# A change to a kernel

A Trainium2 kernel in raw Bass. Each change is traced through the code before it is run; then its result is given, and at the end why.

## The inputs

From the reference program:

~~~python
kernel_name = 'mk_gnn_resnorm_d4_gnn_r32_61b624'
~~~

The reference program's inputs, by name, type and shape:

~~~text
x: float32 [3125, 64]
src: int32 [100000]
dst: int32 [100000]
edge_attr_64: float32 [100000, 64]
edge_type_8: int32 [100000]
L0_gnn_W_self: float32 [64, 64]
L0_gnn_b_self: float32 [64]
L0_gnn_W: float32 [8, 64, 64]
L0_gnn_att_src: float32 [8, 64]
L0_gnn_att_dst: float32 [8, 64]
L0_gnn_bias: float32 [8, 64]
L1_gnn_weight1: float32 [64, 64]
L1_gnn_weight2: float32 [64, 64]
L2_gnn_W_msg: float32 [3, 64, 64]
L2_gnn_W_self: float32 [3, 64, 64]
L2_gnn_b: float32 [3, 64]
L3_gnn_u: float32 [16, 32]
L3_gnn_W1: float32 [128, 128]
L3_gnn_b1: float32 [128]
L3_gnn_W2: float32 [128, 128]
L3_gnn_b2: float32 [128]
L3_gnn_Wa: float32 [128, 224]
L3_gnn_ba: float32 [128]
L3_gnn_Wb: float32 [64, 128]
L3_gnn_bb: float32 [64]
~~~

## The kernel

This version passes the check below. Parts that the changes do not touch are left out, as marked.

~~~python
from contextlib import ExitStack
import concourse.bass as bass
from concourse import mybir
from concourse.alu_op_type import AluOpType as ALU
ACT = mybir.ActivationFunctionType
AX = mybir.AxisListType.X
F32 = mybir.dt.float32
BF16 = mybir.dt.bfloat16
F16 = mybir.dt.float16
I32 = mybir.dt.int32
U32 = mybir.dt.uint32
P = 128
N = 3125
E = 100000
D = 64
# ... lines 16 to 18 left out
NT = -(-N // P)
NP = NT * P
# ... lines 21 to 23 left out
GN = P // R
# ... lines 25 to 27 left out
NB0 = -(-((E + (NG - 1) * (P - 1)) // P + -(-(EP - E) // P)) // (2 * B)) * 2
# ... lines 29 to 39 left out
CW = 512
DC = -(-NP // CW)
RING = 6
AW = NT * GN
SW = AW + NT
SLOTS = NB0 * B + 1
PG = NP // GN
CG = CW // GN
HELD = 4
# ... lines 49 to 53 left out
class Steps:
    def __init__(self, eng, sem):
        self.eng, self.sem, self.n = eng, sem, 0
    def __call__(self, ins):
        self.n += 1
        ins.then_inc(self.sem, 1)
        self.eng.wait_ge(self.sem, self.n)
        return self.n
class Stage(ExitStack):
    def __init__(self, nc):
        super().__init__()
        self.nc, self.sems = nc, []
        self.callback(self.give_back)
    def give_back(self):
        self.nc.clear_and_free_semaphores(self.sems)
        self.nc.all_engine_barrier()
    def semaphore(self, name):
        self.sems.append(self.nc.alloc_semaphore(name=name))
        return self.sems[-1]
# ... lines 73 to 75 left out
        block = c.enter_context(nc.Block())
# ... lines 77 to 117 left out
        def sb(name, shape, dt=F32):
            return c.enter_context(nc.sbuf_tensor(name, shape, dt))
        def sem(name):
            return c.semaphore(name)
# ... lines 122 to 142 left out
        loaded, key_step, hot_ready, hist_ready = sem("loaded"), sem("key_step"), sem("hot_ready"), sem("hist_ready")
# ... lines 144 to 148 left out
        block = c.enter_context(nc.Block())
# ... lines 150 to 249 left out
        def sb(name, shape, dt=F32):
            return c.enter_context(nc.sbuf_tensor(name, shape, dt))
        def sem(name):
            return c.semaphore(name)
# ... lines 254 to 259 left out
        zeros = sb("zeros", [P, GW])
        ones = sb("ones", [P, GW])
        scrap = sb("scrap", [P, GW])
        group = sb("group", [P, 2, B])
# ... lines 264 to 268 left out
        part = sb("part", [P, 1])
        over = sb("over", [P, 4])
        loaded, step_sem, ready, written = sem("sched_loaded"), sem("sched_step"), sem("table_ready"), sem("table_written")
        block = c.enter_context(nc.Block())
# ... lines 273 to 342 left out
        def sb(name, shape, dt=F32):
            return c.enter_context(nc.sbuf_tensor(name, shape, dt))
        def sem(name):
            return c.semaphore(name)
# ... lines 347 to 364 left out
        loaded, watt_ps, watt_ready = sem("tables_loaded"), sem("watt_ps"), sem("watt_ready")
# ... lines 366 to 370 left out
        block = c.enter_context(nc.Block())
# ... lines 372 to 420 left out
        def _(act):
            for t in range(NT):
                act.wait_ge(h_ready, t + 1)
                if t >= 2:
                    act.wait_ge(row_written[t % 2], 16 * (t // 2))
                nc.scalar.copy(rows[:, t % 2, :, 0:D], h_ps[:, t % 2, :].rearrange("p (r f) -> p r f", r=R)).then_inc(h_copied, 1)
# ... lines 427 to 468 left out
        def sb(name, shape, dt=F32):
            return c.enter_context(nc.sbuf_tensor(f"gr_{name}", shape, dt))
        def sem(name):
            return c.semaphore(f"gr_{name}")
        iota_group = sb("iota_group", [P, GW])
        below = sb("below", [P, P], BF16)
# ... lines 475 to 482 left out
        before = c.enter_context(nc.psum_tensor("gr_before", [P, CW], F32))
        column = c.enter_context(nc.psum_tensor("gr_column", [P, CW], F32))
        copied, masks_ready, step_sem, hot_ready = sem("copied"), sem("masks_ready"), sem("step"), sem("hot_ready")
        counted, place_ready, loaded, placed = sem("counted"), sem("place_ready"), sem("loaded"), sem("placed")
        passed, skipped, tail_copied = sem("passed"), sem("skipped"), sem("tail_copied")
        block = c.enter_context(nc.Block())
# ... lines 489 to 528 left out
        def _(pe):
            with pe.If(disorder(mybir.EngineType.PE) > 0):
                pe.wait_ge(masks_ready, 3)
                with pe.Fori(0, EC) as j:
                    pe.wait_ge(hot_ready, j + 1)
                    pe.matmul(before[:, 0:GW], below[:], hot[:], start=True, stop=True)
                    pe.matmul(column[:, 0:GW], ones[:], hot[:], start=True, stop=True).then_inc(counted, 1)
            with pe.Else():
                pe.sem_inc(skipped, 1)
# ... lines 538 to 565 left out
        self.eng, self.sem, self.base, self.n = eng, sem, 0, 0
# ... lines 567 to 571 left out
    def wait(self, back=0):
        self.eng.wait_ge(self.sem, self.base + (self.n - back))
    def step(self, ins):
        self(ins)
        self.wait()
# ... lines 577 to 579 left out
    def __call__(self, per, more=0):
# ... lines 581 to 602 left out
        def sb(name, shape, dt=F32):
            return c.enter_context(nc.sbuf_tensor(f"at_{name}", shape, dt))
        def ps(name, shape, dt=F32):
            return c.enter_context(nc.psum_tensor(name, shape, dt))
        def sem(name):
            return c.semaphore(f"at_{name}")
# ... lines 609 to 634 left out
        sums = ps("sums_ps", [P, 2, CW])
        near = ps("near_ps", [P, 2, CW])
# ... lines 637 to 654 left out
        block = c.enter_context(nc.Block())
# ... lines 656 to 676 left out
            def step(n):
                if n.has(4):
                    load(n, 4)
                if n.it is not None and n.o == RING:
                    records(n.it, CR)
# ... lines 682 to 734 left out
            def keep(n, d, i):
                if i == 0 and n.after(2 - d):
                    act.wait_ge(count_written[(n.o + d) % 2], n.pairs(d) * 16)
                act.wait_ge(near_ready, n(B, d * B + i + 1))
                a.copy(count[:, (n.o + d) % 2, i, 0:AW], near[:, (n.o + d) % 2, 0:AW]).then_inc(count_ready, 1)
# ... lines 740 to 982 left out
        def sb(name, shape, dt=F32):
            return c.enter_context(nc.sbuf_tensor(name, shape, dt))
        def sem(name):
            return c.semaphore(name)
        inv = sb("inv", [P, NG - 1])
        w_self = sb("w_self", [D, D])
# ... lines 989 to 991 left out
        summed = sb("att_summed", [P, NT, D])
# ... lines 993 to 995 left out
        loaded, fin_step, scaled, self_ready = sem("fin_loaded"), sem("fin_step"), sem("fin_scaled"), sem("self_ready")
        group_ready, group_copied, cleared = sem("group_ready"), sem("group_copied"), sem("by_group_cleared")
        moved = [sem("moved0"), sem("moved1")]
        block = c.enter_context(nc.Block())
# ... lines 1000 to 1003 left out
        def _(sp):
            sp.dma_start(w_self[:], k.w_self0).then_inc(loaded, 16)
            sp.dma_start(biases[:], k.bias0).then_inc(loaded, 16)
            sp.wait_ge(cleared, 1)
            for i, (a, b) in enumerate(halves):
                sp.wait_ge(group_copied, b)
                for j in range(8):
                    sp.dma_start(summed[j * GN:(j + 1) * GN, a:b, :], by_group[:, a:b, j, :]).then_inc(moved[i], 16)
# ... lines 1012 to 1048 left out
        def _(act):
            act.wait_ge(cleared, 1)
            for t in range(NT):
                act.wait_ge(group_ready, t + 1)
                w = min(per, groups - t * per)
                nc.scalar.copy(by_group[:, t, 0:w, :], group_ps[0:GN, t % 3, 0:w * D].rearrange("p (j d) -> p j d", d=D)
                               ).then_inc(group_copied, 1)
def layernorm(nc, k, name, x_t=None, out=None, ahead=()):
    with Stage(nc) as c:
        def sb(n, shape, dt=F32):
            return c.enter_context(nc.sbuf_tensor(f"{name}_{n}", shape, dt))
        def sem(n):
            return c.semaphore(f"{name}_{n}")
# ... lines 1062 to 1065 left out
        turned = c.enter_context(nc.psum_tensor(f"{name}_turned", [P, 7, CW], F32))
        ln_step, var_ready, std_ready, normed, turned_ready, stored = (sem("step"), sem("var_ready"), sem("std_ready"),
                                                                       sem("normed"), sem("turned_ready"), sem("stored"))
        copied = sem("copied")
        block = c.enter_context(nc.Block())
# ... lines 1071 to 1094 left out
        def _(act):
            act.wait_ge(var_ready, 1)
            nc.scalar.activation(std[:], var[:], ACT.Sqrt, bias=k.eps[:, 0:1], scale=1.0 / D).then_inc(std_ready, 1)
            if x_t is not None:
                for q in range(0, 7, 2):
                    cols = min(CW, NP - q * CW)
                    act.wait_ge(turned_ready, min(4 * q + 4, NT))
                    nc.scalar.copy(x_t[:, q * CW:q * CW + cols], turned[0:D, q, 0:cols]).then_inc(std_ready, 1)
                act.wait_ge(std_ready, 5)
        if x_t is not None:
            @block.tensor
            def _(pe):
                for t in range(NT):
                    if t in (0, 13):
                        pe.wait_ge(normed, 1 if t == 0 else 2)
                    pe.transpose(turned[0:D, t // 4, (t % 4) * P:(t % 4 + 1) * P], k.x_n[:, t, :],
                                 k.ident[:]).then_inc(turned_ready, 1)
        if ahead:
            @block.sync
            def _(sp):
                for q in ahead:
                    load_chunk(nc, k, sp, q)
        if out is not None:
            @block.sync
            def _(sp):
                sp.wait_ge(normed, 2)
                full = N // P
                sp.dma_start(out[0:full * P, :].rearrange("(t p) d -> p t d", p=P), k.x_n[:, 0:full, :]).then_inc(stored, 16)
                sp.dma_start(out[full * P:N, :], k.x_n[0:N - full * P, full, :]).then_inc(stored, 16)
                sp.wait_ge(stored, 32)
def groups_of_chunk(q):
    return min(CG, PG - q * CG)
def load_chunk(nc, k, sp, q):
    for g in range(0, groups_of_chunk(q), 8):
        a, b = q * CG + g + 8, 8
        _, at = nc.values_load_multi_w_load_instructions(
            k.final_row[0:1, a:a + b], engines=[mybir.EngineType.SP],
            min_val=0, max_val=SLOTS - 1, skip_runtime_bounds_check_because="a visit, or the slot of zeros")
        for j in range(b):
            sp.dma_start(k.chunk[:, q % HELD, g + j:g + j + 1, :], k.slots[:, bass.ds(at[j], 1), 0:AW]
                         ).then_inc(k.chunk_loaded[q % HELD], 16)
def neighbour_sum(nc, k, layer, order):
    name = f"sum{layer}"
    order = list(order)
    degree = layer == 0
    fresh, taken = (AHEAD, 0) if degree else (HELD, HELD)
    with Stage(nc) as c:
        def sb(n, shape, dt=F32):
            return c.enter_context(nc.sbuf_tensor(f"{name}_{n}", shape, dt))
        def sem(n):
            return c.semaphore(f"{name}_{n}")
        S = 5
        M = D + 1 if degree else D
        rest = sb("rest", [P, NT, D])
        parts = sb("parts", [P, NT, 4, D], BF16)
        extra = sb("extra", [P, AW], F16)
        total = c.enter_context(nc.psum_tensor(f"{name}_total", [P, 6, CW], F32))
        extra_ps = c.enter_context(nc.psum_tensor(f"{name}_extra_ps", [P, CW], F32))
# ... lines 1153 to 1157 left out
        used, v_ready, summed, copied, folded = sem("used"), sem("v_ready"), sem("summed"), sem("copied"), sem("folded")
        upper_ready, lower_ready, fold_ready = sem("upper_ready"), sem("lower_ready"), sem("fold_ready")
        step_sem, deg_asked, root_ready = sem("step"), sem("deg_asked"), sem("root_ready")
        past_ready, edge_done = sem("past_ready"), sem("edge_done")
        past = sb("past", [P, CG, GN])
        past_edge = sb("past_edge", [P, GN])
        extra_loaded, extra_ready, extra_added, skipped = (sem("extra_loaded"), sem("extra_ready"), sem("extra_added"),
                                                           sem("skipped"))
        block = c.enter_context(nc.Block())
        cols = [min(CW, NP - q * CW) for q in range(DC)]
        due = {}
# ... lines 1169 to 1172 left out
        def heavy(engine):
            return nc.values_load_multi_w_load_instructions(
                k.heavy_i[0:1, 0:1], engines=[engine], min_val=0, max_val=1,
                skip_runtime_bounds_check_because="0 or 1")[1][0]
        @block.sync
        def _(sp):
# ... lines 1179 to 1183 left out
            def more(i, first):
                at = nc.values_load_multi_w_load_instructions(
                    k.start_row[0:1, bass.ds(i, 1), 2], engines=[mybir.EngineType.SP],
                    min_val=0, max_val=SLOTS - 1, skip_runtime_bounds_check_because="a visit, or the slot of zeros")[1][0]
                if not first:
                    sp.wait_ge(extra_ready, i)
                sp.dma_start(extra[:].unsqueeze(1), k.slots[:, bass.ds(at, 1), 0:AW]).then_inc(extra_loaded, 16)
# ... lines 1191 to 1197 left out
        def _(pe):
            def chunk_sums(i, q):
# ... lines 1200 to 1210 left out
                for t in range(NT):
                    if i == 0 and t % S == 0:
                        pe.wait_ge(v_ready, t // S + 1)
                    near = k.chunk[:, q % HELD, 0:wide[1], t * GN:(t + 1) * GN]
# ... lines 1215 to 1235 left out
            def more(i, first):
# ... lines 1237 to 1240 left out
                for t in range(NT):
                    near = extra[:, t * GN:(t + 1) * GN]
                    for j in range(2):
                        pe.matmul(extra_ps[0:D, 0:GN], parts[:, t, j, :], near, start=False, stop=False,
                                  skip_group_check=True)
# ... lines 1246 to 1267 left out
        def _(dve):
# ... lines 1269 to 1292 left out
            def without_past(i, q):
                n, rows = groups_of_chunk(q), M if degree else P
                now, g = sums_of(i, q), q * CG
                by = lambda a, b: k.minus_past[0:rows, g + a:g + b].unsqueeze(2).to_broadcast([rows, b - a, GN])
                grouped = lambda t: t.rearrange("p (g d) -> p g d", d=GN)
                at = k.agg_t[0:rows, q * CW:q * CW + cols[q]]
# ... lines 1299 to 1318 left out
                if edge is not None:
                    v.tensor_tensor(k.agg_t[0:rows, (q + 1) * CW:(q + 1) * CW + GN], sums_of(i - 1, q + 1)[:, 0:GN],
                                    past_edge[0:rows], ALU.add).then_inc(edge_done, 1)
                v.tensor_tensor(grouped(at[:, GN:]), grouped(now[:, GN:cols[q]]), past[0:rows, 1:n], ALU.add
                                ).then_inc(copied, 1)
            def past_count(i):
                n = 0
                for j in range(i + 1):
                    q, before = order[j], order[j - 1] if j else None
                    n += 1 + (q == 0 or before == q - 1) + (before == q + 1)
                return n
            if not degree:
                for i, q in enumerate(order):
                    dve.wait_ge(used, i + 1)
                    without_past(i, q)
            if degree:
                for i, q in enumerate(order):
                    dve.wait_ge(used, i + 1)
                    if i >= 2:
                        dve.wait_ge(folded, i - 1)
                    v.tensor_copy(lower[:, i % 2, 0:cols[q]], total[0:M, 2 + i % 2, 0:cols[q]]).then_inc(lower_ready, 1)
# ... lines 1340 to 1342 left out
                dve.wait_ge(folded, DC)
                without_past(DC - 1, order[-1])
            dve.wait_ge(copied, DC)
            dve.wait_ge(past_ready, past_count(DC - 1))
            if order[0] > order[-1]:
                dve.wait_ge(edge_done, DC - 1)
            def more(i, first):
                col = nc.values_load_multi_w_load_instructions(
                    k.start_row[0:1, bass.ds(i, 1), 3], engines=[mybir.EngineType.DVE],
                    min_val=0, max_val=NP - GN, skip_runtime_bounds_check_because="the first node of a group")[1][0]
                dve.wait_ge(extra_ready, i + 1)
                if not first:
                    dve.wait_ge(extra_added, i)
                at = k.agg_t[0:M, bass.ds(col, GN)]
                v.tensor_tensor(at, at, extra_ps[0:M, 0:GN], ALU.add).then_inc(extra_added, 1)
            with dve.If(heavy(mybir.EngineType.DVE) > 0):
                dve.wait_ge(copied, DC)
# ... lines 1360 to 1362 left out
                dve.wait_ge(extra_added, NB0)
            with dve.Else():
                dve.sem_inc(skipped, 1)
def turn_columns(pe, k, out_ps, src, rows, ready):
    for t in range(NT):
        pe.transpose(out_ps[:, t // 7, (t % 7) * rows:(t % 7 + 1) * rows], src[0:rows, t * P:(t + 1) * P],
                     k.ident[0:rows, 0:rows]).then_inc(ready, 1)
def degree_layer(nc, k):
    with Stage(nc) as c:
        def sb(n, shape, dt=F32):
            return c.enter_context(nc.sbuf_tensor(f"deg_{n}", shape, dt))
        def sem(n):
            return c.semaphore(f"deg_{n}")
        M = D + 1
# ... lines 1377 to 1381 left out
        turned = c.enter_context(nc.psum_tensor("deg_turned", [P, 7, CW], F32))
        zeroed, loaded, turned_ready, inner_ready = sem("zeroed"), sem("loaded"), sem("turned"), sem("inner_ready")
        prod_ready, prod_copied, back_ready, root_asked = (sem("prod_ready"), sem("prod_copied"), sem("back_ready"),
                                                           sem("root_asked"))
        step_sem, root_ready = sem("steps"), sem("root_ready")
        block = c.enter_context(nc.Block())
        cols = [min(CW, NP - q * CW) for q in range(DC)]
        @block.gpsimd
        def _(pool):
            nc.gpsimd.memset(w1[:], 0.0).then_inc(zeroed, 1)
            nc.gpsimd.memset(w2[:], 0.0).then_inc(zeroed, 1)
            pool.wait_ge(zeroed, 2)
            nc.gpsimd.memset(w1[D:M, D:M], 1.0).then_inc(zeroed, 1)
        @block.sync
        def _(sp):
            sp.wait_ge(zeroed, 2)
            sp.dma_start(w1[0:D, 0:D], k.w1_1).then_inc(loaded, 16)
            sp.dma_start(w2[:, 0:D], k.w1_2).then_inc(loaded, 16)
        @block.tensor
        def _(pe):
            for t in range(NT):
                pe.transpose(turned[0:D, t // 4, (t % 4) * P:(t % 4 + 1) * P], k.feat[:, t, :],
                             k.ident[:]).then_inc(turned_ready, 1)
            pe.wait_ge(loaded, 32)
            pe.wait_ge(zeroed, 3)
            for q in range(DC):
                pe.wait_ge(inner_ready, q + 1)
                pe.matmul(turned[0:M, q, 0:cols[q]], w1[:], k.agg_t[0:M, q * CW:q * CW + cols[q]], start=True, stop=False)
                pe.matmul(turned[0:M, q, 0:cols[q]], w2[:], inner[:, q * CW:q * CW + cols[q]], start=False,
                          stop=True).then_inc(prod_ready, 1)
            pe.wait_ge(prod_copied, DC)
            turn_columns(pe, k, turned, rst_t, M, back_ready)
        @block.scalar
        def _(act):
            for q in range(DC):
                act.wait_ge(prod_ready, q + 1)
                nc.scalar.copy(rst_t[:, q * CW:q * CW + cols[q]], turned[0:M, q, 0:cols[q]]).then_inc(prod_copied, 1)
            act.wait_ge(root_asked, 4)
            nc.scalar.activation(root[:], root[:], ACT.Sqrt).then_inc(root_ready, 1)
        @block.vector
        def _(dve):
            v = nc.vector
            step = Steps(dve, step_sem)
            for q in range(DC):
                dve.wait_ge(turned_ready, min(4 * q + 4, NT))
                v.tensor_tensor(inner[:, q * CW:q * CW + cols[q]], turned[0:D, q, 0:cols[q]],
                                k.agg_t[0:D, q * CW:q * CW + cols[q]], ALU.mult).then_inc(inner_ready, 1)
            for b in range(4):
                t0, t1 = 7 * b, min(7 * b + 7, NT)
                dve.wait_ge(back_ready, t1)
                part = turned[:, b, 0:(t1 - t0) * M].rearrange("p (t m) -> p t m", m=M)
                v.tensor_scalar(root[:, t0:t1], part[:, :, D], 1.0, None, ALU.max).then_inc(root_asked, 1)
            dve.wait_ge(root_ready, 1)
            step(v.reciprocal(root[:], root[:]))
            for b in range(4):
                t0, t1 = 7 * b, min(7 * b + 7, NT)
                part = turned[:, b, 0:(t1 - t0) * M].rearrange("p (t m) -> p t m", m=M)
# ... lines 1439 to 1499 stand in the diff
            return c.enter_context(nc.sbuf_tensor(f"et_{n}", shape, dt))
        def sem(n):
            return c.semaphore(f"et_{n}")
        w1a = sb("w1a", [D, H])
        rest = sb("rest", [P, 2, 4, H])
        b2 = sb("b2", [3, H])
        b2_part = sb("b2_part", [3, 3, H], BF16)
        b2_rest = sb("b2_rest", [3, H])
        b2_sum = sb("b2_sum", [3, H])
        tile_f = sb("tile_f", [P, NV])
        y_ps = c.enter_context(nc.psum_tensor("y_ps", [P, 7, CW], F32))
        loaded, y_ready, step_sem = sem("loaded"), sem("y_ready"), sem("step")
        block = c.enter_context(nc.Block())
        @block.sync
        def _(sp):
            sp.dma_start(w1a[:], k.w1a).then_inc(loaded, 16)
            sp.dma_start(b2[:], k.b2_rows).then_inc(loaded, 16)
            sp.dma_start(k.w1b[:], k.w1b_in).then_inc(loaded, 16)
            sp.dma_start(k.w2[:], k.w2_in).then_inc(loaded, 16)
            sp.dma_start(k.b1[:], k.b1_in).then_inc(loaded, 16)
            sp.dma_start(tile_f[:], k.visit_f[1, 1:1 + NV].partition_broadcast(P)).then_inc(loaded, 16)
            sp.dma_start(k.visit_row[:], k.visit_i[2:4, :].rearrange("(a i) c -> a i c", a=1)).then_inc(loaded, 16)
        @block.tensor
        def _(pe):
            pe.wait_ge(loaded, 112)
            for t in range(NT):
                pe.matmul(y_ps[:, t // 4, (t % 4) * H:(t % 4 + 1) * H], k.x_t[:, t * P:(t + 1) * P], w1a[:],
                          start=True, stop=True).then_inc(y_ready, 1)
        @block.vector
        def _(dve):
            v = nc.vector
            step = Steps(dve, step_sem)
            step(v.memset(k.y[:, NT:NT + 1], 0.0))
            for q in range(7):
                t0, t1 = 4 * q, min(4 * q + 4, NT)
                w = t1 - t0
                dve.wait_ge(y_ready, t1)
                src = y_ps[:, q, 0:w * H].rearrange("p (t h) -> p t h", h=H)
                step(v.tensor_copy(k.y[:, t0:t1, 0], src))
                step(v.tensor_tensor(rest[:, q % 2, 0:w], src, k.y[:, t0:t1, 0], ALU.subtract))
                step(v.tensor_copy(k.y[:, t0:t1, 1], rest[:, q % 2, 0:w]))
                step(v.tensor_tensor(k.y[:, t0:t1, 2], rest[:, q % 2, 0:w], k.y[:, t0:t1, 1], ALU.subtract))
# ... lines 1542 to 1544 left out
            step(v.tensor_tensor(b2_rest[:], b2[:], b2_part[:, 0], ALU.subtract))
            step(v.tensor_copy(b2_part[:, 1], b2_rest[:]))
            step(v.tensor_tensor(b2_part[:, 2], b2_rest[:], b2_part[:, 1], ALU.subtract))
            step(v.tensor_scalar(b2_sum[:], b2_part[:, 0], k.ident[0:3, 0:1], None, ALU.mult))
            for i in (1, 2):
                step(v.scalar_tensor_tensor(b2_sum[:], b2_part[:, i], k.ident[0:3, i:i + 1], b2_sum[:], ALU.mult, ALU.add))
# ... lines 1551 to 1553 left out
def edge_loop(nc, k):
    with Stage(nc) as c:
        def sb(n, shape, dt=F32):
            return c.enter_context(nc.sbuf_tensor(f"el_{n}", shape, dt))
        def ps(n, shape, dt=F32):
            return c.enter_context(nc.psum_tensor(f"el_{n}", shape, dt))
        def sem(n):
            return c.semaphore(f"el_{n}")
# ... lines 1562 to 1564 left out
        near = sb("near", [P, 2, B])
# ... lines 1566 to 1586 left out
        step_sem, ends_ready, miss_ready, miss_t_ready, hit_t_ready = (sem("step"), sem("ends_ready"), sem("miss_ready"),
# ... lines 1588 to 1593 left out
        block = c.enter_context(nc.Block())
# ... lines 1595 to 1597 left out
        def _(sp):
            def body(it, first):
                for s in range(2):
                    _, offs = nc.values_load_multi_w_load_instructions(
                        k.visit_row[0:1, 0, bass.ds(it * (2 * B) + s * B, B)], engines=[mybir.EngineType.SP],
                        min_val=0, max_val=EP, skip_runtime_bounds_check_because="clamped to the table's end")
# ... lines 1604 to 1606 left out
                    for u in range(B):
                        sp.dma_start(rec[:, s, u, :], k.attr[bass.ds(offs[u], P), :]).then_inc(rec_loaded[s], 16)
                        sp.dma_start(pair[:, s, u, :], k.meta[bass.ds(offs[u], P), 2:4]).then_inc(rec_loaded[s], 16)
# ... lines 1610 to 1630 left out
        def _(pe):
# ... lines 1632 to 1654 left out
            def tiles_of(m):
                return nc.values_load_multi_w_load_instructions(
                    k.visit_row[0:1, 1, bass.ds(m * B, B)], engines=[mybir.EngineType.PE],
                    min_val=0, max_val=NT, skip_runtime_bounds_check_because="clamped to the spare tile")[1]
# ... lines 1659 to 1691 left out
            def body(it, first, last):
                for j in range(4):
# ... lines 1694 to 1701 left out
                    if not (last and j == 3):
                        if h == 1:
                            tiles = state["next"] = tiles_of(it * 2 + (s + 1))
                        else:
                            tiles = state["now"] if s == 0 else state["next"]
# ... lines 1707 to 1711 left out
                state["now"] = tiles_of(it * 2)
# ... lines 1713 to 1832 left out
def node_update(nc, k):
    with Stage(nc) as c:
        def sb(n, shape, dt=F32):
            return c.enter_context(nc.sbuf_tensor(f"nu_{n}", shape, dt))
        def sem(n):
            return c.semaphore(f"nu_{n}")
        part = sb("part", [P, NACC, NT, H])
# ... lines 1840 to 1845 left out
        ps = c.enter_context(nc.psum_tensor("nu_ps", [P, 7, CW], F32))
        ps_u = c.enter_context(nc.psum_tensor("nu_ps_u", [P, CW], F32))
        loaded, w_loaded, step_sem, mean_ready, turned, u_ready, ba_ready = (
            sem("loaded"), sem("w_loaded"), sem("step"), sem("mean_ready"), sem("turned"), sem("u_ready"), sem("ba_ready"))
        mean_copied, z_ready, z_done, o_ready, o_done, back, pre_done = (
            sem("mean_copied"), sem("z_ready"), sem("z_done"), sem("o_ready"), sem("o_done"), sem("back"), sem("pre_done"))
        block = c.enter_context(nc.Block())
        cols = [min(CW, NP - q * CW) for q in range(DC)]
        @block.sync
        def _(sp):
            for a in range(NACC):
                sp.dma_start(part[:, a], k.sums_flat[a][0:NP, :].rearrange("(t p) h -> p t h", p=P)).then_inc(loaded, 16)
            for dst, src in ((wa_x, k.wa_x), (wa_m, k.wa_m), (wa_u, k.wa_u), (wb, k.wb), (ba, k.ba), (bb, k.bb), (u0, k.u0)):
                sp.dma_start(dst[:], src).then_inc(w_loaded, 16)
# ... lines 1860 to 1879 left out
        def _(act):
            act.wait_ge(ba_ready, 1)
            for q in range(DC):
                act.wait_ge(z_ready, q + 1)
                nc.scalar.activation(z[:, q * CW:q * CW + cols[q]], ps[:, q, 0:cols[q]], ACT.Relu,
                                     bias=ba_u[:, 0:1]).then_inc(z_done, 1)
            for q in range(DC):
                act.wait_ge(o_ready, q + 1)
                nc.scalar.activation(o_t[:, q * CW:q * CW + cols[q]], ps[0:D, q, 0:cols[q]], ACT.Identity,
                                     bias=bb[:, 0:1]).then_inc(o_done, 1)
        @block.vector
        def _(dve):
            v = nc.vector
            step = Steps(dve, step_sem)
# ... lines 1894 to 1902 left out
            for q in range(DC):
                dve.wait_ge(turned, min(4 * q + 4, NT))
                v.tensor_copy(mean_t[:, q * CW:q * CW + cols[q]], ps[:, q, 0:cols[q]]).then_inc(mean_copied, 1)
            for b in range(4):
                t0, t1 = 7 * b, min(7 * b + 7, NT)
                dve.wait_ge(back, t1)
                v.tensor_tensor(k.pre[:, t0:t1, :], k.x_n[:, t0:t1, :],
                                ps[:, b, 0:(t1 - t0) * D].rearrange("p (t m) -> p t m", m=D), ALU.add).then_inc(pre_done, 1)
# ... lines 1911 to 1913 left out
def gnn_stack_kernel(nc, x_rows, x_cols, src, dst, edge_type, edge_attr, w_cat, w_t, att_src, att_dst,
# ... lines 1915 to 1917 left out
    k.x_rows, k.x_cols, k.src, k.dst, k.type, k.edge_attr = x_rows, x_cols, src, dst, edge_type, edge_attr
    k.w_cat, k.w_t, k.att_src, k.att_dst = w_cat, w_t, att_src, att_dst
    k.w_self0, k.bias0, k.w1_1, k.w1_2 = w_self0, bias0, w1_1, w1_2
    k.w_msg, k.w_self2, k.bias2 = w_msg, w_self2, bias2
    k.w1a, k.w1b_in, k.w2_in, k.b1_in, k.b2_rows = w1a, w1b, w2, b1, b2_rows
    k.wa_x, k.wa_m, k.wa_u, k.u0, k.wb, k.ba, k.bb = wa_x, wa_m, wa_u, u0, wb, ba, bb
    def dram(name, shape, dt=F32):
        return nc.dram_tensor(name, shape, dt, kind="Internal").ap()
    k.sums_flat = [dram(f"sums{a}", [NP + P, H]) for a in range(NACC)]
    k.slots = dram("slots", [P, SLOTS, SW], F16)
# ... lines 1928 to 1936 left out
    with ExitStack() as c:
        def sb(name, shape, dt=F32):
            return c.enter_context(nc.sbuf_tensor(name, shape, dt))
        c.enter_context(nc.allow_non_contiguous_dma(reason="tables of a few thousand words, laid out once"))
# ... lines 1941 to 1943 left out
        k.iota_low = sb("iota_low", [P, P], F16)
        k.iota_wide = sb("iota_wide", [P, AW], F16)
        k.carry_by = sb("carry_by", [P, 2, P], F16)
        k.spare_col = sb("spare_col", [P, 1])
        k.ones_f = sb("ones_f", [P, P])
        k.ident = sb("ident", [P, P])
        k.ident_b = sb("ident_b", [P, P], BF16)
        k.zero_b = sb("zero_b", [P, CW], BF16)
        k.tri = sb("tri", [P, P])
        k.below = sb("below", [P, P])
        k.relations = sb("relations", [P, GN])
# ... lines 1955 to 1962 left out
        k.minus_past = sb("minus_past", [P, GW])
        k.heavy_i = sb("heavy_i", [1, 1], I32)
        k.x_n = sb("x_n", [P, NT, D])
        k.pre = sb("pre", [P, NT, D])
        k.eps = sb("eps", [P, 1])
        k.x_t = sb("x_t", [D, NP])
        with ExitStack() as c0:
            def sb0(name, shape, dt=F32):
                return c0.enter_context(nc.sbuf_tensor(name, shape, dt))
            k.zero = sb0("zero", [P, ZW])
            with ExitStack() as ck:
                k.group_f = ck.enter_context(nc.sbuf_tensor("group_f", [P, EC], F32))
                k.starts = ck.enter_context(nc.sbuf_tensor("starts", [P, GW], F32))
                constants(nc, k)
                edge_keys(nc, k)
                schedule(nc, k)
                group_records(nc, k)
            with ExitStack() as c1:
                def sb1(name, shape, dt=F32):
                    return c1.enter_context(nc.sbuf_tensor(name, shape, dt))
                k.self_v = sb1("self_v", [P, NV])
                k.dst_v = sb1("dst_v", [P, NV])
                k.dst_parts = sb1("dst_parts", [P, 3, NV], BF16)
                k.fresh = sb1("fresh", [P, NV // B, B + 1])
                k.group_v = sb1("group_v", [P, NV])
                k.att_row = sb1("att_row", [1, 2, NV], I32)
                k.acc = sb1("acc", [P, NG + 1, TW])
                node_tables(nc, k)
                attention(nc, k)
                finish_attention(nc, k)
        with ExitStack() as c2:
            def sb2(name, shape, dt=F32):
# ... lines 1995 to 2001 stand in the diff
            for q in range(AHEAD):
                k.chunk_due[q] += 16 * groups_of_chunk(q)
            layernorm(nc, k, "ln0", x_t=k.x_t, ahead=range(AHEAD))
# ... lines 2005 to 2014 stand in the diff
                return c3.enter_context(nc.sbuf_tensor(name, shape, dt))
            k.y = sb3("y", [P, NT + 1, 3, H], BF16)
            k.w1b = sb3("w1b", [D, H])
            k.w2 = sb3("w2", [H, H])
            k.b1 = sb3("b1", [H, 1])
            k.b2_parts = sb3("b2_parts", [3, 4, H], BF16)
            k.ones_b = sb3("ones_b", [3, P], BF16)
            k.visit_row = sb3("visit_row", [1, 2, NV], I32)
            k.tile_base = sb3("tile_base", [P, NV])
            edge_tables(nc, k)
            edge_loop(nc, k)
        node_update(nc, k)
        layernorm(nc, k, "ln3", out=out)
def layout(i):
    import numpy as np
    def pad(a, rows, value):
        return np.concatenate([a, np.full((rows - a.shape[0],) + a.shape[1:], value, a.dtype)])
    w, w1, wa = i["L0_gnn_W"], i["L3_gnn_W1"], i["L3_gnn_Wa"]
    x = pad(i["x"], NP, 0)
    arrays = {
        "x_rows": x, "x_cols": x.T,
        "src": pad(i["src"], EP + P, PAD_NODE), "dst": pad(i["dst"], EP + P, PAD_NODE),
# ... lines 2037 to 2041 left out
        "w_msg": i["L2_gnn_W_msg"], "w_self2": i["L2_gnn_W_self"], "bias2": i["L2_gnn_b"].T,
# ... lines 2043 to 2060 left out
~~~

## The check

Each version is built for the chip and then run in the instruction-level simulator with its race detector on. The run must end, and the outputs must be finite and agree with the reference within bounds. A version can fail by a data race, a semaphore race, a deadlock, NaN or inf, wrong values, a read of memory that it has not written, or a refusal by the build. The simulator fills memory that was never written with NaN and refuses most reads of bytes that still belong to an earlier tile.

## Change 1, to the kernel above

~~~diff
--- before.py
+++ after.py
@@ -1439,61 +1439,275 @@
                 step(v.tensor_tensor(k.pre[:, t0:t1, :], part[:, :, 0:D],
                                      root[:, t0:t1].unsqueeze(2).to_broadcast([P, t1 - t0, D]), ALU.mult))
                 step(v.tensor_tensor(k.pre[:, t0:t1, :], k.pre[:, t0:t1, :], k.x_n[:, t0:t1, :], ALU.add))
-def linear_layer(nc, k, i):
-    last = i == 2
+def message_layers(nc, k, orders):
     with Stage(nc) as c:
         def sb(n, shape, dt=F32):
-            return c.enter_context(nc.sbuf_tensor(f"lin{i}_{n}", shape, dt))
+            return c.enter_context(nc.sbuf_tensor(f"msg_{n}", shape, dt))
         def sem(n):
-            return c.semaphore(f"lin{i}_{n}")
-        w_msg = sb("w_msg", [P, D])
-        w_self = sb("w_self", [D, D])
-        bias = sb("bias", [D, 1])
-        prod = c.enter_context(nc.psum_tensor(f"lin{i}_prod", [P, DC, CW], F32))
-        loaded, prod_ready, x_ready, turned_ready, x_copied = (sem("loaded"), sem("prod_ready"), sem("x_ready"),
-                                                               sem("turned_ready"), sem("x_copied"))
+            return c.semaphore(f"msg_{n}")
+        L, S = 3, 5
+        parts = sb("parts", [P, 2, NT, 4, D], BF16)
+        rest = sb("rest", [P, S, D])
+        extra = sb("extra", [P, AW], F16)
+        extra_t = sb("extra_t", [D, NP])
+        past = sb("past", [P, CG, GN])
+        past_edge = sb("past_edge", [P, GN])
+        w_msg = sb("w_msg", [P, L, D])
+        w_self = sb("w_self", [D, L, D])
+        bias = sb("bias", [D, L])
+        total = c.enter_context(nc.psum_tensor("msg_total", [P, 3, CW], F32))
+        prod = c.enter_context(nc.psum_tensor("msg_prod", [P, 2, CW], F32))
+        turned = c.enter_context(nc.psum_tensor("msg_turned", [P, 2, CW], F32))
+        extra_ps = c.enter_context(nc.psum_tensor("msg_extra_ps", [P, CW], F32))
+        used, copied, edge_done, past_ready = sem("used"), sem("copied"), sem("edge_done"), sem("past_ready")
+        parts_ready, prod_ready, x_ready, turned_ready = sem("parts_ready"), sem("prod_ready"), sem("x_ready"), sem("turned_ready")
+        w_loaded, step_sem, first_ready, summed = sem("w_loaded"), sem("step"), sem("first_ready"), sem("summed")
+        extra_loaded, extra_ready, extra_added, skipped = (sem("extra_loaded"), sem("extra_ready"), sem("extra_added"),
+                                                           sem("skipped"))
         block = c.enter_context(nc.Block())
         cols = [min(CW, NP - q * CW) for q in range(DC)]
+        due = {}
+        for l, order in enumerate(orders):
+            for i, q in enumerate(order):
+                if i >= HELD:
+                    k.chunk_due[q % HELD] += 16 * groups_of_chunk(q)
+                due[l, q] = k.chunk_due[q % HELD]
+        def tiles(q):
+            return range(4 * q, min(4 * q + 4, NT))
+        def edges(l, i):
+            n = 0
+            for m in range(l + 1):
+                for j in range(DC if m < l else i + 1):
+                    n += j > 0 and orders[m][j - 1] == orders[m][j] + 1
+            return n
+        def heavy(engine):
+            return nc.values_load_multi_w_load_instructions(
+                k.heavy_i[0:1, 0:1], engines=[engine], min_val=0, max_val=1,
+                skip_runtime_bounds_check_because="0 or 1")[1][0]
         @block.sync
         def _(sp):
-            sp.dma_start(w_msg[0:D, :], k.w_msg[i]).then_inc(loaded, 16)
-            sp.dma_start(w_msg[D:P, :], k.w_msg[i]).then_inc(loaded, 16)
-            sp.dma_start(w_self[:], k.w_self2[i]).then_inc(loaded, 16)
-            sp.dma_start(bias[:], k.bias2[:, i:i + 1]).then_inc(loaded, 16)
+            for i in range(L):
+                sp.dma_start(w_msg[0:D, i], k.w_msg[i]).then_inc(w_loaded, 16)
+                sp.dma_start(w_msg[D:P, i], k.w_msg[i]).then_inc(w_loaded, 16)
+                sp.dma_start(w_self[:, i], k.w_self2[i]).then_inc(w_loaded, 16)
+            sp.dma_start(bias[:], k.bias2).then_inc(w_loaded, 16)
+            def more(l, i, first):
+                at = nc.values_load_multi_w_load_instructions(
+                    k.start_row[0:1, bass.ds(i, 1), 2], engines=[mybir.EngineType.SP],
+                    min_val=0, max_val=SLOTS - 1, skip_runtime_bounds_check_because="a visit, or the slot of zeros")[1][0]
+                if l or not first:
+                    sp.wait_ge(extra_ready, l * NB0 + i)
+                sp.dma_start(extra[:].unsqueeze(1), k.slots[:, bass.ds(at, 1), 0:AW]).then_inc(extra_loaded, 16)
+            for l, order in enumerate(orders):
+                with sp.If(heavy(mybir.EngineType.SP) > 0):
+                    more(l, 0, True)
+                    with sp.Fori(1, NB0) as i:
+                        more(l, i, False)
+                with sp.Else():
+                    sp.sem_inc(skipped, 1)
+                for i, q in enumerate(order):
+                    if i >= HELD:
+                        sp.wait_ge(used, l * DC + i - HELD + 1)
+                        load_chunk(nc, k, sp, q)
         @block.tensor
         def _(pe):
-            pe.wait_ge(loaded, 64)
-            for q in range(DC):
-                pe.matmul(prod[0:D, q, 0:cols[q]], w_self[:], k.x_t[:, q * CW:q * CW + cols[q]], start=True, stop=False)
-                pe.matmul(prod[0:D, q, 0:cols[q]], w_msg[:], k.agg_t[:, q * CW:q * CW + cols[q]], start=False,
-                          stop=True).then_inc(prod_ready, 1)
-            pe.wait_ge(x_ready, DC)
-            turn_columns(pe, k, prod, k.x_t, D, turned_ready)
+            def sums(l, i, some, first, last):
+                q = orders[l][i]
+                out = total[:, i % 3, 0:cols[q]].rearrange("p (g d) -> p g d", d=GN)
+                for t in some:
+                    near = k.chunk[:, q % HELD, 0:groups_of_chunk(q), t * GN:(t + 1) * GN]
+                    pe.matmul(out, parts[:, l % 2, t, 0:2, :].rearrange("p i d -> p (i d)"), near, start=(t == first),
+                              stop=False)
+                    m = pe.matmul(out, parts[:, l % 2, t, 2:4, :].rearrange("p i d -> p (i d)"), near, start=False,
+                                  stop=(t == last))
+                if t == last:
+                    m.then_inc(used, 1)
+            def free_bank(l, i):
+                n = l * DC + i
+                if n >= 3:
+                    pe.wait_ge(copied, n - 1)
+                    if edges(l, i) > 1:
+                        pe.wait_ge(edge_done, edges(*divmod(n - 2, DC)))
+                if i >= HELD:
+                    pe.wait_ge(k.chunk_loaded[orders[l][i] % HELD], due[l, orders[l][i]])
+            def linear(l, i):
+                q, n = orders[l][i], l * DC + i
+                at = slice(q * CW, q * CW + cols[q])
+                if n == 0:
+                    pe.wait_ge(w_loaded, 16 * (3 * L + 1))
+                pe.wait_ge(copied, l * DC + min(i + 2, DC))
+                pe.wait_ge(edge_done, edges(l, min(i + 1, DC - 1)))
+                if n >= 2:
+                    pe.wait_ge(x_ready, n - 1)
+                pe.matmul(prod[0:D, n % 2, 0:cols[q]], w_self[:, l], k.x_t[:, at], start=True, stop=False)
+                pe.matmul(prod[0:D, n % 2, 0:cols[q]], w_msg[:, l], k.agg_t[:, at], start=False, stop=True
+                          ).then_inc(prod_ready, 1)
+            def turn(l, i):
+                q, n = orders[l][i], l * DC + i
+                pe.wait_ge(x_ready, n + 1)
+                if n >= 2:
+                    pe.wait_ge(parts_ready, n - 1)
+                for t in tiles(q):
+                    m = pe.transpose(turned[:, n % 2, (t % 4) * D:(t % 4 + 1) * D], k.x_t[:, t * P:(t + 1) * P],
+                                     k.ident[0:D, 0:D])
+                m.then_inc(turned_ready, 1)
+            def more(l, i, first):
+                pe.wait_ge(extra_loaded, l * (NB0 * 16) + i * 16 + 16)
+                if l or not first:
+                    pe.wait_ge(extra_added, l * (NB0 + 1) + i)
+                pe.matmul(extra_ps[0:D, 0:GN], k.zero_b[:, 0:D], k.zero_b[:, 0:GN], start=True, stop=False)
+                for t in range(NT):
+                    near = extra[:, t * GN:(t + 1) * GN]
+                    for j in range(3):
+                        pe.matmul(extra_ps[0:D, 0:GN], parts[:, l % 2, t, j, :], near, start=False, stop=False,
+                                  skip_group_check=True)
+                pe.matmul(extra_ps[0:D, 0:GN], k.zero_b[:, 0:D], k.zero_b[:, 0:GN], start=False,
+                          stop=True).then_inc(extra_ready, 1)
+            for l, order in enumerate(orders):
+                free_bank(l, 0)
+                if l == 0:
+                    for b in range(NT // S):
+                        pe.wait_ge(first_ready, b + 1)
+                        sums(0, 0, range(b * S, b * S + S), 0, NT - 1)
+                else:
+                    before = orders[l - 1]
+                    first, last = tiles(before[0])[0], tiles(before[-1])[-1]
+                    def ready(j):
+                        pe.wait_ge(parts_ready, (l - 1) * DC + j + 1)
+                        sums(l, 0, tiles(before[j]), first, last)
+                    ready(0)
+                    ready(1)
+                    linear(l - 1, 5)
+                    turn(l - 1, 4)
+                    ready(2)
+                    linear(l - 1, 6)
+                    turn(l - 1, 5)
+                    ready(3)
+                    ready(4)
+                    turn(l - 1, 6)
+                    ready(5)
+                    ready(6)
+                with pe.If(heavy(mybir.EngineType.PE) > 0):
+                    more(l, 0, True)
+                    with pe.Fori(1, NB0) as i:
+                        more(l, i, False)
+                with pe.Else():
+                    pe.sem_inc(skipped, 1)
+                for i in range(1, DC):
+                    free_bank(l, i)
+                    sums(l, i, range(NT), 0, NT - 1)
+                    if i >= 2:
+                        linear(l, i - 2)
+                    if i >= 3:
+                        turn(l, i - 3)
+            turn(L - 1, 4)
+            linear(L - 1, 5)
+            linear(L - 1, 6)
+            turn(L - 1, 5)
+            turn(L - 1, 6)
         @block.scalar
         def _(act):
-            for q in range(DC):
-                act.wait_ge(prod_ready, q + 1)
-                nc.scalar.activation(k.x_t[:, q * CW:q * CW + cols[q]], prod[0:D, q, 0:cols[q]],
-                                     ACT.Identity if last else ACT.Relu, bias=bias[:, 0:1]).then_inc(x_ready, 1)
+            for l, order in enumerate(orders):
+                for i, q in enumerate(order):
+                    n = l * DC + i
+                    act.wait_ge(prod_ready, n + 1)
+                    nc.scalar.activation(k.x_t[:, q * CW:q * CW + cols[q]], prod[0:D, n % 2, 0:cols[q]],
+                                         ACT.Identity if l == L - 1 else ACT.Relu, bias=bias[:, l:l + 1]).then_inc(x_ready, 1)
         @block.vector
         def _(dve):
-            for b in range(4):
-                t0, t1 = 7 * b, min(7 * b + 7, NT)
-                dve.wait_ge(turned_ready, t1)
-                part = prod[:, b, 0:(t1 - t0) * D].rearrange("p (t m) -> p t m", m=D)
-                if last:
-                    nc.vector.tensor_tensor(k.pre[:, t0:t1, :], part, k.x_skip[:, t0:t1, :], ALU.add).then_inc(x_copied, 1)
-                else:
-                    nc.vector.tensor_copy(k.x_n[:, t0:t1, :], part).then_inc(x_copied, 1)
-            dve.wait_ge(x_copied, 4)
-def keep(nc, k):
-    with Stage(nc) as c:
-        kept = c.semaphore("kept")
-        block = c.enter_context(nc.Block())
-        @block.vector
-        def _(dve):
-            nc.vector.tensor_copy(k.x_skip[:], k.x_n[:]).then_inc(kept, 1)
-            dve.wait_ge(kept, 1)
+            v = nc.vector
+            step = Steps(dve, step_sem)
+            pasts = [0]
+            sums_done = [0]
+            def grouped(t):
+                return t.rearrange("p (g d) -> p g d", d=GN)
+            def by(q, a, b):
+                return k.minus_past[:, q * CG + a:q * CG + b].unsqueeze(2).to_broadcast([P, b - a, GN])
+            def counted(ins):
+                pasts[0] += 1
+                ins.then_inc(past_ready, 1)
+            def without_past(l, i):
+                order, q = orders[l], orders[l][i]
+                n, now, m = groups_of_chunk(q), total[:, i % 3, 0:cols[q]], l * DC + i
+                at = k.agg_t[:, q * CW:q * CW + cols[q]]
+                more_at = k.agg_t[0:D, q * CW:q * CW + cols[q]]
+                extra_at = extra_t[:, q * CW:q * CW + cols[q]]
+                below = i > 0 and order[i - 1] == q - 1
+                above = i > 0 and order[i - 1] == q + 1
+                dve.wait_ge(used, m + 1)
+                if m:
+                    dve.wait_ge(copied, m)
+                if edges(l, i) - above > 0:
+                    dve.wait_ge(edge_done, edges(l, i) - above)
+                counted(v.tensor_tensor(past[:, 1:n], grouped(now[:, 0:cols[q] - GN]), by(q, 1, n), ALU.mult))
+                if below:
+                    counted(v.tensor_tensor(past[:, 0:1], grouped(total[:, (i - 1) % 3, CW - GN:CW]), by(q, 0, 1), ALU.mult))
+                if q == 0:
+                    counted(v.memset(past[:, 0:1], 0.0))
+                if above:
+                    counted(v.tensor_tensor(past_edge[:].unsqueeze(1), grouped(now[:, CW - GN:CW]), by(q + 1, 0, 1), ALU.mult))
+                dve.wait_ge(past_ready, pasts[0])
+                f = 0 if below or q == 0 else 1
+                counted(v.tensor_tensor(grouped(at[:, f * GN:]), grouped(now[:, f * GN:]), past[:, f:n], ALU.add))
+                if above:
+                    e, u = slice((q + 1) * CW, (q + 1) * CW + GN), (i - 1) % 3
+                    counted(v.tensor_tensor(k.agg_t[:, e], total[:, u, 0:GN], past_edge[:], ALU.add))
+                    dve.wait_ge(past_ready, pasts[0])
+                    v.tensor_tensor(k.agg_t[0:D, e], k.agg_t[0:D, e], extra_t[:, e], ALU.add).then_inc(edge_done, 1)
+                dve.wait_ge(past_ready, pasts[0])
+                v.tensor_tensor(more_at[:, f * GN:], more_at[:, f * GN:], extra_at[:, f * GN:], ALU.add).then_inc(copied, 1)
+            def split(l, i):
+                q, n = orders[l][i], l * DC + i
+                t0, t1 = tiles(q)[0], tiles(q)[-1] + 1
+                src = turned[:, n % 2, 0:(t1 - t0) * D].rearrange("p (t m) -> p t m", m=D)
+                dve.wait_ge(turned_ready, n + 1)
+                if l == L - 1:
+                    v.tensor_tensor(k.pre[:, t0:t1], src, k.x_n[:, t0:t1], ALU.add).then_inc(parts_ready, 1)
+                    return
+                to = parts[:, (l + 1) % 2, t0:t1]
+                if n:
+                    dve.wait_ge(parts_ready, n)
+                step(v.tensor_copy(to[:, :, 0], src))
+                step(v.tensor_tensor(rest[:, 0:t1 - t0], src, to[:, :, 0], ALU.subtract))
+                step(v.tensor_copy(to[:, :, 1], rest[:, 0:t1 - t0]))
+                v.tensor_tensor(to[:, :, 2], rest[:, 0:t1 - t0], to[:, :, 1], ALU.subtract).then_inc(parts_ready, 1)
+            def more(l, i):
+                col = nc.values_load_multi_w_load_instructions(
+                    k.start_row[0:1, bass.ds(i, 1), 3], engines=[mybir.EngineType.DVE],
+                    min_val=0, max_val=NP - GN, skip_runtime_bounds_check_because="the first node of a group")[1][0]
+                dve.wait_ge(extra_ready, l * NB0 + i + 1)
+                dve.wait_ge(extra_added, l * (NB0 + 1) + i + 1)
+                at = extra_t[:, bass.ds(col, GN)]
+                v.tensor_tensor(at, at, extra_ps[0:D, 0:GN], ALU.add).then_inc(extra_added, 1)
+            step(v.memset(parts[:, :, :, 3], 0.0))
+            for b in range(NT // S):
+                t = slice(b * S, b * S + S)
+                if b:
+                    dve.wait_ge(first_ready, b)
+                step(v.tensor_copy(parts[:, 0, t, 0], k.x_n[:, t]))
+                step(v.tensor_tensor(rest[:], k.x_n[:, t], parts[:, 0, t, 0], ALU.subtract))
+                step(v.tensor_copy(parts[:, 0, t, 1], rest[:]))
+                v.tensor_tensor(parts[:, 0, t, 2], rest[:], parts[:, 0, t, 1], ALU.subtract).then_inc(first_ready, 1)
+            step(v.memset(extra_t[:], 0.0))
+            dve.wait_ge(first_ready, NT // S)
+            for l in range(L):
+                with dve.If(heavy(mybir.EngineType.DVE) > 0):
+                    if l:
+                        dve.wait_ge(copied, l * DC)
+                        dve.wait_ge(edge_done, max(edges(l - 1, DC - 1), 1))
+                    v.memset(extra_t[:], 0.0).then_inc(extra_added, 1)
+                    with dve.Fori(0, NB0) as i:
+                        more(l, i)
+                    dve.wait_ge(extra_added, (l + 1) * (NB0 + 1))
+                with dve.Else():
+                    dve.sem_inc(skipped, 1)
+                for i in range(DC):
+                    without_past(l, i)
+                    if i >= 3:
+                        split(l, i - 3)
+                for i in range(4, DC):
+                    split(l, i)
+            dve.wait_ge(parts_ready, L * DC)
 def edge_tables(nc, k):
     with Stage(nc) as c:
         def sb(n, shape, dt=F32):
@@ -1995,7 +2209,6 @@
                 return c2.enter_context(nc.sbuf_tensor(name, shape, dt))
             k.agg_t = sb2("agg_t", [P, NP])
             k.feat = sb2("feat", [P, NT, D])
-            k.x_skip = sb2("x_skip", [P, NT, D])
             k.chunk = sb2("chunk", [P, HELD, CG, AW], F16)
             k.chunk_loaded = [c2.enter_context(nc.semaphore(f"chunk_loaded{s}")) for s in range(HELD)]
             k.chunk_due = [0] * HELD
@@ -2005,10 +2218,8 @@
             neighbour_sum(nc, k, 0, range(DC))
             degree_layer(nc, k)
             layernorm(nc, k, "ln1", x_t=k.x_t)
-            keep(nc, k)
-            for i in range(3):
-                neighbour_sum(nc, k, i + 1, range(DC) if i % 2 else range(DC - 1, -1, -1))
-                linear_layer(nc, k, i)
+            down, up = list(range(DC - 1, -1, -1)), list(range(DC))
+            message_layers(nc, k, [down, up, down])
             layernorm(nc, k, "ln2", x_t=k.x_t)
         with ExitStack() as c3:
             def sb3(name, shape, dt=F32):
~~~

### Trace

1. Hunks in order.
- Hunk 1 replaces `linear_layer` and `keep` with `message_layers`. It allocates PSUM `total` (3 banks), `prod` (2), `turned` (2) and `extra_ps` (1). It allocates SBUF `parts`, `rest`, `extra`, `extra_t`, `past`, `past_edge` and weights for three layers. It adds about sixteen semaphores and programs for SP, PE, ACT and DVE.
- Hunk 2 drops `k.x_skip` (6400 bytes a partition).
- Hunk 3 replaces the three rounds of `neighbour_sum` and `linear_layer` by one call with orders down, up, down.

2. Sizes. P = 128 and N = 3125, so NT = 25, NP = 3200 and DC = 7, with six chunks of 512 columns and one of 128. The name r32 and `GN = P // R` suggest GN = 4, giving AW = 100 and CG = 128. PSUM takes 3 + 2 + 2 + 1 = 8 banks, which is exactly all of them. SBUF in the new stage is 25600 (parts) + 12800 (extra_t) + 2048 (past) + 1280 (rest) + about 1800, near 43.5 KB. `chunk` is 102400, and `agg_t`, `feat`, `x_n`, `pre`, `x_t` are 44800 together. The remaining constants have left-out lines, so the total cannot be formed; the visible part leaves about 22 KB below the usable 208 KiB.

3. Do the starting chunks match? The degree round runs upward over 0..6 with four held, leaving 3, 4, 5, 6. `down` starts 6, 5, 4, 3, and those reuse `q % HELD` slots without a load. At i = 4, SP waits `used >= 1` and loads q = 2 into slot 2, which held chunk 6, the one just used. PE waits `chunk_loaded[2]` for `due[0, 2]`. Each layer's last four chunks are the next one's first four, so this is consistent.

4. The start of `parts`. DVE steps the memset of the fourth part, then for each b writes three parts and increments `first_ready`. PE waits `first_ready, b + 1` and runs five tiles; NT // S = 5 covers all 25. `rest` is rewritten only after `first_ready >= b`. `extra_t` is cleared with a step before the branch. This holds for either branch of `heavy`.

5. Layer 0, first trips. PE issues sums(0,0) to bank 0, sums(0,1) to bank 1, and sums(0,2) to bank 2. linear(0,0) waits `copied >= 2` and the edge count edges(0,1) = 1. DVE gives both after `used >= 2`. At i = 3, free_bank has n = 3, waits `copied >= 2` and edges(0,3) = 3 > 1, so `edge_done >= edges(0,1) = 1`. Bank 0's old content (n = 0) is read by without_past(0,0) and by the edge in without_past(0,1), both closed by those waits. The bank rotation is sound inside a layer.

6. Middle trip i = 5 in layer 0. free_bank waits `copied >= 4` and `edge_done >= edges(0,3) = 3`. The bank is 2, last held by n = 2, whose readers are n = 2 and the edge of n = 3. linear(0,3) waits `copied >= 5`, and turn(0,2) waits `x_ready >= 3` and `parts_ready >= 1`. DVE's split(0,0) follows without_past(0,3), needing `used >= 4`, already issued. No circular wait appears.

7. Last trip i = 6. It waits `copied >= 5` and `edge_done >= 4`. The bank is 6 % 3 = 0, last held by n = 3. sums(0,6) raises `used` to 7. Then linear(0,4) waits `copied >= min(6, 7) = 6`, with edges(0,5) = 5. turn(0,3) waits `x_ready >= 4` and `parts_ready >= 2`.

8. The passage into layer 1. Is bank 0 free for sums(1,0)? `free_bank(1, 0)` has n = 7 and executes `pe.wait_ge(copied, n - 1)`, that is `copied >= 6`. The count assumes the bank's previous holder was n - 3 = 4. But the address is `total[:, i % 3, ...]`, not n % 3. With i = 0 the bank is 0, and the previous holder in bank 0 is (0, 6), n = 6. Since DC = 7 is not a multiple of 3, the rotation restarts one step after bank 0 was just written. Its reader, without_past(0,6), raises `copied` to 7, one more than the wait asks. The edge wait is `edges(*divmod(5, 7))` = edges(0,5) = 5, whereas without_past(0,6) contributes edge 6.

9. Can a later wait close it? Next on PE is `ready(0)`: `parts_ready >= (0) * 7 + 0 + 1 = 1`, then `sums(1, 0, tiles(6), 24, 3)`. Tile 24 equals `first`, so its matmul has `start=True` and writes bank 0 over all 128 partitions. `parts_ready` 1 comes from split(0,0), which DVE executes after without_past(0,3). The DVE sequence is without_past(0,5), split(0,2), without_past(0,6), split(0,3). turn(0,3) asks only `parts_ready >= 2`, which is split(0,1). `x_ready >= 4` depends on linear(0,3), which needed `copied >= 5`. None of these carries the completion of without_past(0,6).

10. ready(1) asks `parts_ready >= 2`, also met before without_past(0,6). Only linear(0,5), afterwards, asks `copied >= min(7, 7) = 7`. By then tiles 24 and 20..23 have been multiplied into bank 0. without_past(0,6) meanwhile reads `now = total[:, 0, 0:512]` twice for the products and once for the addition, after `used >= 7`. The PE write and the DVE reads touch the same bank and partitions with no order between them. The Trainium skill's PSUM page says TensorE against VectorE on one bank and quadrant at once is a collision, and unsynchronised overlap is not arbitrated. The finding does not depend on `heavy`, because PE's branch comes after these sums.

11. Does anything stop earlier? Without_past(0,6) needs only `used >= 7`, `copied >= 6`, `edge_done >= 5` and its own `past_ready`; all come. `prod` and `turned` use n % 2 with waits on `x_ready` and `parts_ready` two back, so they are closed. The weights wait is 16 * 10 = 160 against ten DMAs. No deadlock precedes the overlap.

12. Other layers: free_bank(2,0) has n = 14, waits `copied >= 13`, while bank 0 belongs to n = 13, whose reader raises 14. The fault recurs. For i = 1 in layer 1, n = 8 waits `copied >= 7` and bank 1's holder n = 4 is long read.

13. Weighing. The unordered PE write against DVE's read of `msg_total` bank 0 at the layer boundary stands on the printed waits for every input; wrong sums could follow, but the race is met first. Space is a lesser doubt. The forecast is a data race.

Verdict before the run: it fails with a data race (chance of passing: 4 in 100).

### Result

The version failed with a data race.

~~~text
PsumBankConflict: PSUM bank conflict (core 0): DVE READ(msg_total) and the earlier PE WRITE(msg_total) both use PSUM bank 0, partitions 0-31, and nothing orders them: the earlier instruction is PE instruction #5236 and engine DVE is only synchronized with PE instructions through #5220.
Prior Instruction I-12772 :  PE Matmult out=[dt.float32@msg_total_set:[[1536, 128], [1, 512]]] in=[dt.float16@chunk_set+368:[[51200, 128], [400, 32], [1, 16]], dt.bfloat16@msg_parts_set+12416:[[12800, 128], [1, 128]]] start_tensor_calc=False stop_tensor_calc=False tile_size=(128, 128) tile_position=(0, 0) 
Current Instruction I-14262 : DVE TensorTensor wait:S[msg_edge_done]>=5 out=[dt.float32@msg_past_set+16:[[512, 128], [1, 496]]] in=[dt.float32@msg_total_set:[[1536, 128], [1, 496]], dt.float32@minus_past_set+1:[[208, 128], [1, 31], [0, 16]]] op=AluOpType.mult  update:S[msg_past_ready]++1
~~~

## Trying a fix

Steps 8 to 10 found it: PE #5236 is `ready(1)`'s tile 23 in bank 0; the DVE read waiting `msg_edge_done` >= 5 is `without_past(0, 6)`. Banks must follow `n`, as `free_bank` counts. Separately, PE's `extra_added` wait omits the counted memset.

~~~diff
--- before.py
+++ after.py
@@ -1514,5 +1514,5 @@
             def sums(l, i, some, first, last):
                 q = orders[l][i]
-                out = total[:, i % 3, 0:cols[q]].rearrange("p (g d) -> p g d", d=GN)
+                out = total[:, (l * DC + i) % 3, 0:cols[q]].rearrange("p (g d) -> p g d", d=GN)
                 for t in some:
                     near = k.chunk[:, q % HELD, 0:groups_of_chunk(q), t * GN:(t + 1) * GN]
@@ -1555,5 +1555,5 @@
                 pe.wait_ge(extra_loaded, l * (NB0 * 16) + i * 16 + 16)
                 if l or not first:
-                    pe.wait_ge(extra_added, l * (NB0 + 1) + i)
+                    pe.wait_ge(extra_added, l * (NB0 + 1) + i + 1)
                 pe.matmul(extra_ps[0:D, 0:GN], k.zero_b[:, 0:D], k.zero_b[:, 0:GN], start=True, stop=False)
                 for t in range(NT):
@@ -1629,5 +1629,5 @@
             def without_past(l, i):
                 order, q = orders[l], orders[l][i]
-                n, now, m = groups_of_chunk(q), total[:, i % 3, 0:cols[q]], l * DC + i
+                n, now, m = groups_of_chunk(q), total[:, (l * DC + i) % 3, 0:cols[q]], l * DC + i
                 at = k.agg_t[:, q * CW:q * CW + cols[q]]
                 more_at = k.agg_t[0:D, q * CW:q * CW + cols[q]]
@@ -1642,5 +1642,5 @@
                 counted(v.tensor_tensor(past[:, 1:n], grouped(now[:, 0:cols[q] - GN]), by(q, 1, n), ALU.mult))
                 if below:
-                    counted(v.tensor_tensor(past[:, 0:1], grouped(total[:, (i - 1) % 3, CW - GN:CW]), by(q, 0, 1), ALU.mult))
+                    counted(v.tensor_tensor(past[:, 0:1], grouped(total[:, (m - 1) % 3, CW - GN:CW]), by(q, 0, 1), ALU.mult))
                 if q == 0:
                     counted(v.memset(past[:, 0:1], 0.0))
@@ -1651,5 +1651,5 @@
                 counted(v.tensor_tensor(grouped(at[:, f * GN:]), grouped(now[:, f * GN:]), past[:, f:n], ALU.add))
                 if above:
-                    e, u = slice((q + 1) * CW, (q + 1) * CW + GN), (i - 1) % 3
+                    e, u = slice((q + 1) * CW, (q + 1) * CW + GN), (m - 1) % 3
                     counted(v.tensor_tensor(k.agg_t[:, e], total[:, u, 0:GN], past_edge[:], ALU.add))
                     dve.wait_ge(past_ready, pasts[0])
~~~

With the bank taken from `n`, layer 1 starts in bank 1, whose readers, the trips 4 and 5, are covered by `copied >= 6` and `edge_done >= 5`. Layer 2 likewise. The added 1 makes PE wait for the previous addition out of `extra_ps`; DVE reaches its memset without needing PE's extra product, so no cycle arises. No space changes. The remaining doubt is a later fault hidden by the early stop. Chance of passing: 82 in 100.

The patched version passed the check.

The run confirms the bank hunks together: the conflict is gone and the check passes; the patched version was not run on a chip. They cure the fault. The `extra_added` hunk is right by the printed counts, but no run tested it alone; at the first trip of layers 1 and 2 it also waits for the memset, which is more order than needed. The first trip of layer 0 has no such wait. Longer waits in `free_bank` could have kept `i % 3`.

## Why change 1 failed

The rule comes from the message and the PSUM page: accesses of two engines to one bank and quadrant must be ordered. Before the change the `neighbour_sum` and the `linear_layer` of each layer each had their own `Stage`, whose `give_back` ends in `all_engine_barrier`, so no bank was reused across layers unordered. A chip is exposed to harm: the page gives PSUM_COLLISION and wrong reads for an overlap, and tile 24's `start` may overwrite unread sums.

The trace in hindsight. Steps 8 to 10 decided it, naming the bank, both instructions' places and the wait that was one short. Step 2 is false in "suggest GN = 4, giving AW = 100 and CG = 128": the message's access patterns show GN = 16, AW = 400 and CG = 32. It guessed GN from the kernel name, since the line setting R is left out. Its small buffers, "about 1800", are then 2412 bytes (`extra` 800, `past_edge` 64, weights and bias 1548); `chunk` stays 102400. Its "about 22 KB" for the visible part is too high as well: it leaves out constants whose lines are printed, such as `zero_b` (1024 bytes) and `minus_past` (832). The finding does not depend on GN. The trace did not count the memset among the `extra_added` increments, so it missed that PE's wait in `more` was one short on every trip after a layer's first. Step 12's recurrence at layer 2 was not reached in the failing version; the patched version's continuous count removes it. The space doubt was already settled when the failing version was built and run.

To carry over. When a rotation of PSUM banks runs across layers, check that each wait freeing a bank covers every reader of what that bank last held, which is simplest when the index and the waits use the same running count; an index restarting each layer can break a lag-based wait if the layer length is not a multiple of the bank count.
